# A change to a kernel

A Trainium2 kernel in raw Bass. Each change is traced through the code before it is run; then its result is given, and at the end why.

## The inputs

From the reference program:

~~~python
kernel_name = 'mk_lm_tower_d1_tok_ids768_r4_bb73b2'
~~~

The reference program's inputs, by name, type and shape:

~~~text
x: int32 [64, 128]
L0_tok_emb: float32 [50257, 192]
L0_attn_W_qkv: float32 [192, 4608]
L0_attn_b_qkv: float32 [4608]
L0_attn_W_proj: float32 [1536, 192]
L0_attn_b_proj: float32 [192]
L0_ffn_switch_w: float32 [192, 8]
L0_ffn_switch_b: float32 [8]
L0_ffn_w1: float32 [8, 192, 768]
L0_ffn_b1: float32 [8, 768]
L0_ffn_w2: float32 [8, 768, 192]
L0_ffn_b2: float32 [8, 192]
~~~

## The kernel

This version passes the check below. Parts that the changes do not touch are left out, as marked.

~~~python
from contextlib import ExitStack
import concourse.bass as bass
from concourse import mybir
ALU = mybir.AluOpType
ACT = mybir.ActivationFunctionType
AX = mybir.AxisListType
F32 = mybir.dt.float32
F16 = mybir.dt.float16
BF16 = mybir.dt.bfloat16
I32 = mybir.dt.int32
U16 = mybir.dt.uint16
U8 = mybir.dt.uint8
P = 128
B, T = 64, 128
N = B * T
D = 192
HEADS = 8
HD = HEADS * D
DH = D // 2
DT = D // 3
TQ = HD // P
GT = T // HEADS
G = N // GT
TG = G // P
CG = P // GT
UNIT = 2
CU = P // UNIT
CHUNKS = (G + 1 + CG - 1) // CG
# ... lines 29 to 33 left out
MS = 4
MU = MS * CG
FILLS = 8
# ... lines 37 to 39 left out
NCOL = 28
TILE = 32
# ... lines 42 to 44 left out
FROM = GT + 4
BIG = FROM + GT
BYTES = BIG + 2
PAY = BYTES + 2 * T
def build(nc, x, emb, w_qkv, b_qkv, w_proj, b_proj, sw, sb_, w1, b1, w2, b2, out):
    ctx = ExitStack()
    with ctx:
        def sb(name, shape, dt=F32):
            return ctx.enter_context(nc.sbuf_tensor(name, shape, dt))
        def sem(name):
            return ctx.enter_context(nc.semaphore(name))
        bx_d = nc.dram_tensor("bx_d", (CHUNKS * P, 2 * D + 3), F32, kind="Internal").ap()
        out_rows = out.rearrange("b t d -> (b t) d")
# ... lines 58 to 64 left out
        XT_R = 11 * HD // 2
        hz = area[:, XT_R + 3 * P:XT_R + 3 * P + D]
# ... lines 67 to 73 stand in the diff
        wsw_s = sb("wsw_s", [DH + 1, 2, E])
        w1_s = sb("w1_s", [DH + 1, 2, E, F])
# ... lines 76 to 81 left out
        ones = sb("ones", [P, P])
# ... lines 83 to 102 left out
        m16 = sb("m16", [P, CHUNKS + 1])
        flags = sb("flags", [P, CHUNKS + 1])
        iota_q8 = sb("iota_q8", [MU, 2])
        slot_of = sb("slot_of", [MU, 4])
        unit_of = sb("unit_of", [MU, HEADS, GT], BF16)
        unit_of_k = sb("unit_of_k", [MU, GT, HEADS], BF16)
        units = sb("units", [MU, HEADS, GT], BF16)
        others = sb("others", [MU, MS, P], BF16)
        sides = sb("sides", [MU, 2, P], BF16)
        nbq = sb("nbq", [MU, 2], BF16)
        q8r = sb("q8r", [MU, 1])
        warm = sb("warm", [1, 1])
# ... lines 115 to 138 left out
        place = sb("place", [P, 1])
# ... lines 140 to 145 left out
        mult = sb("mult", [P, 1])
        cur = sb("cur", [P, NCOL])
# ... lines 148 to 170 left out
        ends = sb("ends", [P, E, SPARE])
        place_s = sb("place_s", [P, 4])
# ... lines 173 to 185 stand in the diff
        p0 = zero0[:, D + 1:D + 2]
        e0 = zero0[:, D + 2:D + 3]
        xp0 = sb("xp0", [P, D])
        dz = sb("dz", [P, D])
        cz = sb("cz", [P, D])
        az = sb("az", [P, D])
        banks = [ctx.enter_context(nc.psum_tensor(f"bank{i}", [P, 512], F32)) for i in range(8)]
        mm = banks[0:4]
        PV_BANK = (1, 3, 0, 2)
        ps_s = banks[4:6]
        ps_t = banks[6]
# ... lines 197 to 203 stand in the diff
        ps_l = ps_m[:, D + 2 * P:D + 2 * P + E]
        ps_z0 = ps_m[:, 0:D + 3]
        ps_c0 = ps_t[:, 2 * GT:2 * GT + D]
# ... lines 207 to 213 stand in the diff
        ps_zl8 = ps_t[:, 2 * P:2 * P + E]
        ps_cum = ps_t[:, 0:E]
        ps_cnt = ps_t[:, E:2 * E]
        ps_o = ps_m[:, 0:D]
# ... lines 218 to 220 left out
        ps_row = ps_t[:, 0:PAY - FROM]
# ... lines 222 to 224 left out
        RB = 8
# ... lines 226 to 240 left out
        at_q = cut(work, 2 * HEADS * P)
        at_k = cut(work, 2 * HEADS * P)
# ... lines 243 to 255 stand in the diff
        xs = cut(area, 2 * SLOTS)[0:DH + 1, :].rearrange("p (h s) -> p h s", h=2)
# ... lines 257 to 279 left out
        bslot_i = cut(area, 1).bitcast(I32)
# ... lines 281 to 284 left out
        zt = work[:, 0:GT * D].rearrange("p (r d) -> p r d", r=GT)
        s_x_in = sem("s_x_in")
        s_wqkv_in = sem("s_wqkv_in")
        s_wproj_in = sem("s_wproj_in")
# ... lines 289 to 292 left out
        s_bqk = sem("s_bqk")
# ... lines 294 to 298 left out
        s_mask = sem("s_mask")
# ... lines 300 to 311 left out
        s_mult = sem("s_mult")
        s_ln = sem("s_ln")
        s_lnm = sem("s_lnm")
        s_sides = sem("s_sides")
# ... lines 316 to 320 left out
        s_tile_mm = sem("s_tile_mm")
        s_act_tiles = sem("s_act_tiles")
        s_dve_tiles = sem("s_dve_tiles")
# ... lines 324 to 329 stand in the diff
        s_p = sem("s_p")
        s_pt_mm = sem("s_pt_mm")
        s_pt = sem("s_pt")
# ... lines 333 to 342 left out
        s_bz = sem("s_bz")
# ... lines 344 to 360 left out
        s_zlog = sem("s_zlog")
# ... lines 362 to 367 stand in the diff
        s_onehot = sem("s_onehot")
# ... lines 369 to 395 left out
        s_zt = sem("s_zt")
# ... lines 397 to 400 left out
        s_az = sem("s_az")
# ... lines 402 to 411 stand in the diff
            sp.sem_inc(s_yo_act, 2)
# ... lines 413 to 419 stand in the diff
            for h in range(2):
                sp.dma_start(wqk_s[DT * h:DT * (h + 1), :, :], w_qkv[:, h * HD:(h + 1) * HD].rearrange("(c p) n -> p c n", c=3)).then_inc(s_wqkv_in, 16)
            sp.wait_ge(s_moved, 16)
            sp.dma_start(w1_s[0:DH, 1, :, :], w1[:, DH:D, :].rearrange("e p f -> p e f")).then_inc(s_w1_in, 16)
            for h in range(2):
                sp.dma_start(w1_s[DH:DH + 1, h, :, :], b1.rearrange("(o e) f -> o e f", o=1)).then_inc(s_w1_in, 16)
            sp.dma_start(b2_s[:, :], b2).then_inc(s_w2_in, 16)
            sp.wait_ge(s_counts, 1)
            n = sp.value_load(counts_i[0:1, 0:1], min_val=1, max_val=CHUNKS)
            with sp.Fori(0, n) as c:
                for i in range(2):
                    sp.wait_ge(s_dve_tiles, c * 11 + 2 * i + 2)
                    sp.sem_inc(s_sp_steps, 1)
                    for j in (2 * i, 2 * i + 1, 2 * i + 4, 2 * i + 5):
# ... lines 434 to 444 stand in the diff
                sp.wait_ge(s_yo_mm, j * 4 + 4)
                sp.sem_inc(s_sp_steps, 1)
                sp.dma_start(bx[:, :], bx_d[bass.ds(j * P, P), :]).then_inc(s_cur_in, 16)
            sp.wait_ge(s_cur_in, n * 16 + 16)
            sp.sem_inc(s_sp_steps, 1)
            sp.wait_ge(s_fill_out, 16 * FILLS)
            sp.nop()
        @block.gpsimd
        def _(pool):
# ... lines 454 to 534 left out
            for k in range(1, MS):
                pool.tensor_scalar(slot_of[:, 2:3], slot_of[:, 0:1], float(CG * k), None, ALU.is_ge)
                pool.drain()
                pool.tensor_tensor(slot_of[:, 1:2], slot_of[:, 1:2], slot_of[:, 2:3], ALU.add)
                pool.drain()
            pool.tensor_scalar(slot_of[:, 2:3], slot_of[:, 1:2], -float(CG), None, ALU.mult)
            pool.drain()
# ... lines 542 to 548 stand in the diff
            pool.tensor_scalar(unit_of_k[:, :, :], unit_of_k[:, :, :], -1.0, 1.0, ALU.mult, ALU.add)
            pool.drain()
# ... lines 551 to 562 stand in the diff
                pool.tensor_scalar(s[:, 9:10], s[:, 7:8], EPS, None, ALU.add)
                pool.drain()
                pool.tensor_tensor(s[:, 8:9], s[:, 9:10], minus_half[:, :], ALU.pow).then_inc(s_dev, 1)
            pool.wait_ge(s_counts, 1)
            n = pool.value_load(counts_i[0:1, 0:1], min_val=1, max_val=CHUNKS)
            with pool.Fori(0, n) as c:
# ... lines 569 to 575 stand in the diff
                                        bounds_check=4 * G - 1, oob_is_err=False).then_inc(s_moved, 16)
            pool.wait_ge(s_w2_in, 16 * (FC + 1))
            with pool.Fori(0, n) as j:
                pool.wait_ge(s_extra, j + 1)
                pool.sem_inc(s_pool_steps, 1)
                for t in range(SPARE):
                    e = pool.value_load(extra_i[0:1, t:t + 1], min_val=0, max_val=E - 1)
                    last = pool.tensor_copy(w2_x[:, t, :, :], w2_s[:, :, bass.ds(e, 1), :].rearrange("p f e d -> p f (e d)"))
                last.then_inc(s_w2_x, 1)
                pool.wait_ge(s_yo_act, j * 2 + 2)
# ... lines 586 to 605 stand in the diff
                pool.wait_ge(s_yo_dve, n * 2 + i + 1)
                pool.sem_inc(s_pool_steps, 1)
                chunk_out(i)
            pool.wait_ge(s_moved, n * 48 + 32)
            pool.sem_inc(s_pool_steps, 1)
            pool.wait_ge(s_z_out, 32)
            pool.nop()
        @block.scalar
        def _(se):
            se.dma_start(bqk_in[:, :], b_qkv[0:2 * HD].rearrange("(t p) -> t p", p=P)).then_inc(s_bqkv_in, 16)
            se.dma_start(bv_s[0:1, :], b_qkv[2 * HD:3 * HD].rearrange("(o n) -> o n", o=1)).then_inc(s_bqkv_in, 16)
            se.dma_start(b96_in, b_qkv.rearrange("(j p) -> j p", p=DH)).then_inc(s_bqkv_in, 16)
            se.dma_start(v8, b_qkv[2 * HD:3 * HD].rearrange("(j p) -> j p", p=D)).then_inc(s_bqkv_in, 16)
# ... lines 619 to 636 left out
            se.activation(z8[:, 0:8], ps_z8, ACT.Exp, bias=z8[:, 19:20]).then_inc(s_p8, 1)
            se.wait_ge(s_p8_mm, 1)
            se.activation(z8[:, 8:16], ps_p8, ACT.Copy, scale=1.0 / (TILE * float(D) ** 0.5)).then_inc(s_p8t, 1)
# ... lines 640 to 649 stand in the diff
            se.copy(xz[:, :], ps_za).then_inc(s_za, 1)
            se.wait_ge(s_zb_mm, 1)
            se.activation(hz[:, :], ps_zb, ACT.Identity, accum_out=za[:, 0:1])
# ... lines 653 to 655 left out
            se.activation(xz[:, :], hz[:, :], ACT.Square, bias=za[:, 1:2], accum_out=za[:, 2:3]).then_inc(s_zvar, 1)
            se.wait_ge(s_xz_mm, 1)
# ... lines 658 to 665 stand in the diff
                se.wait_ge(s_rows_mm, c + 1)
                se.copy(rowp[:, :], ps_from).then_inc(s_rowp, 1)
# ... lines 668 to 698 stand in the diff
                se.sem_inc(s_act_steps, 1)
                se.dma_start(bx_d[bass.ds(c * P, P), :], bx[:, :]).then_inc(s_bx_out, 16)
# ... lines 701 to 703 left out
            def gelu(j, g):
                for i in range(2):
                    se.wait_ge(s_h_mm, j * 6 + 2 * g + i + 1)
                    se.activation(hg[:, g % 2, 384 * i:384 * (i + 1)], mm[2 * (g % 2) + i][:, 0:384], ACT.Gelu).then_inc(s_hg, 1)
            def hidden_turned(j, g, parts):
                for i in range(parts):
                    se.wait_ge(s_ht_mm, j * 6 + 2 * g + i + 1)
                    se.copy(ht[:, 3 * i:3 * i + 3, :].rearrange("p f s -> p (f s)"), ps_s[i][:, 0:384]).then_inc(s_ht_act, 1)
# ... lines 712 to 715 left out
            with se.Fori(0, n) as j:
                se.activation(warm[:, :], ones[0:1, 0:1], ACT.Gelu)
                se.wait_ge(s_xs_mm, j + 1)
                se.copy(xs[0:DH, 0, :], ps_s[0][0:DH, 0:SLOTS]).then_inc(s_xs_act, 1)
                se.wait_ge(s_extra, j + 1)
                se.sem_inc(s_act_steps, 1)
# ... lines 722 to 728 left out
                out_stored(j, 0)
# ... lines 730 to 736 stand in the diff
                    se.copy(yo[:, 4 * i * D:(4 * i + 2) * D], mm[2 * i][:, 0:2 * D]).then_inc(s_yo_act, 1)
            se.nop()
        @block.tensor
        def _(pe):
# ... lines 741 to 747 left out
            pe.transpose(ps_b96, b96_in, ident[0:6 * HEADS, 0:6 * HEADS]).then_inc(s_b96_mm, 1)
# ... lines 749 to 752 left out
            pe.transpose(ps_bqk, bqk_in[:, :], ident[0:2 * TQ, 0:2 * TQ]).then_inc(s_bqk_mm, 1)
            for i in range(4):
                pe.matmul(mm[i][:, 0:384], ones[0:1, :], bv_s[0:1, 384 * i:384 * (i + 1)], start=True, stop=True).then_inc(s_bv_mm, 1)
# ... lines 756 to 771 stand in the diff
            pe.matmul(ps_zb, ones[0:1, :], bproj_s[0:1, :], start=True, stop=False)
            pe.matmul(ps_zb, ones[:, :], xz, start=False, stop=True).then_inc(s_zb_mm, 1)
            pe.wait_ge(s_consts, 1)
            pe.wait_ge(s_xz, 1)
            turn_rows(xz, ps_t[:, 0:P], ps_t[:, P:2 * P]).then_inc(s_xz_mm, 1)
            pe.wait_ge(s_xzt, 1)
            pe.matmul(ps_zl8, xft[:, 0, :], wsw_s[:, 0, :], start=True, stop=False)
            pe.matmul(ps_zl8, xft[0:DH, 1, :], wsw_s[0:DH, 1, :], start=False, stop=True).then_inc(s_zlog_mm, 1)
            pe.wait_ge(s_zlog, 1)
# ... lines 781 to 789 left out
            def run_idle(k, bank=mm[3]):
                for i in range(k):
                    pe.matmul(bank[:, :], ones_h[:, :], pay[:, :, :].rearrange("p t k -> p (t k)")[:, 0:512], start=True, stop=True)
# ... lines 793 to 798 left out
            with pe.Fori(0, n) as c:
# ... lines 800 to 823 left out
                lower, upper = slice(0, DT), slice(DT, P)
                for i in range(2):
                    vs = slice(384 * i, 384 * (i + 1))
                    for t in range(3):
                        a_ = pe.matmul(mm[i][:, 0:384], xt_r[lower, t, :], wv_s[lower, t, vs], start=t == 0, stop=t == 2)
                        b_ = pe.matmul(mm[2 + i][:, 0:384], xt_r[upper, t, :], wv_s[upper, t, vs], start=t == 0, stop=t == 2)
                    a_.then_inc(s_tile_mm, 1)
                    b_.then_inc(s_tile_mm, 1)
                pe.wait_ge(s_xt, c * 2 + 2)
# ... lines 833 to 839 stand in the diff
                        for t in range(3):
                            a_ = pe.matmul(mm[y % 2][:, os], wqk_s[lower, t, fs], xt[lower, t, :], start=t == 0, stop=t == 2)
                            b_ = pe.matmul(mm[2 + y % 2][:, os], wqk_s[upper, t, fs], xt[upper, t, :], start=t == 0, stop=t == 2)
                    a_.then_inc(s_tile_mm, 1)
                    b_.then_inc(s_tile_mm, 1)
                pe.wait_ge(s_sides, c + 1)
# ... lines 846 to 863 stand in the diff
                    for g in range(4 * half, 4 * half + 4):
                        last = pe.transpose(ps_t[:, P * (g % 4):P * (g % 4 + 1)], ex[:, g, :], ident[:, :])
                    last.then_inc(s_pt_mm, 1)
                pe.wait_ge(s_v_moved, c * 128 + 256)
                for i in range(4):
# ... lines 869 to 886 stand in the diff
                turn_rows(xf, ps_x, ps_x2).then_inc(s_xft_mm, 1)
                pe.wait_ge(s_xft, c + 1)
                pe.matmul(ps_l, xft[:, 0, :], wsw_s[:, 0, :], start=True, stop=False)
                pe.matmul(ps_l, xft[0:DH, 1, :], wsw_s[0:DH, 1, :], start=False, stop=True).then_inc(s_l_mm, 1)
# ... lines 891 to 899 left out
            def first_of(g, t, h, i):
                k_ = DH + h
# ... lines 902 to 993 left out
        def _(dve):
            def then(ins):
                dve.drain()
# ... lines 997 to 1030 left out
            for w in (4, 2, 1):
                a, b_ = RB - 2 * w, RB - w
# ... lines 1033 to 1047 left out
            dve.tensor_scalar(cls[:, 2, :], cnt, 0.0, None, ALU.is_equal).then_inc(s_cls, 1)
# ... lines 1049 to 1056 left out
            dve.tensor_tensor(pos4[:, :, :].rearrange("p t r -> p (t r)"), ibase[:, :], lagm[:, :], ALU.subtract)
            then(dve.scalar_tensor_tensor(out=plc[:, :, :], in0=plc[:, :, :], scalar=-1.0, in1=m4[:, :, :], op0=ALU.add, op1=ALU.mult))
            dve.tensor_tensor(pay[:, :, 0:GT], pos4[:, :, :], m4[:, :, :], ALU.mult)
# ... lines 1060 to 1068 stand in the diff
            dve.tensor_copy(pay[:, :, RANKZ], rank[:, 2, :])
            then(dve.tensor_scalar(tot_i[:, 1:2], tot_i[:, 0:1], 1016, None, ALU.bitwise_and))
# ... lines 1071 to 1079 left out
            def norm(dst, src_, s, count):
                then(dve.bn_stats(s[:, 0:6], src_))
                dve.bn_aggr(s[:, 6:8], s[:, 0:6]).then_inc(s_var, 1)
                dve.wait_ge(s_dev, count)
                return dve.tensor_scalar(dst, src_, s[:, 6:7], s[:, 8:9], ALU.subtract, ALU.mult)
# ... lines 1085 to 1094 stand in the diff
                for t in range(TG):
                    dve.tensor_scalar(pick[:, t, :], iota_ru[:, :], ab[:, t:t + 1], None, ALU.is_equal)
                    dve.tensor_scalar(pick2[:, t, :], iota_rb[:, :], ab[:, TG + t:TG + t + 1], None, ALU.is_equal)
# ... lines 1098 to 1107 left out
                then(dve.scalar_tensor_tensor(out=zpos[:, :], in0=ps_row[:, 0:GT], scalar=place[:, :], in1=rowp[:, 0:GT], op0=ALU.is_equal, op1=ALU.mult,
                                              accum_out=pos[:, :]))
                then(dve.scalar_tensor_tensor(out=zid[:, :], in0=iota_c[:, :, :].rearrange("p a i -> p (a i)"), scalar=pos[:, :], in1=ps_row[:, BYTES - FROM:PAY - FROM],
# ... lines 1111 to 1137 stand in the diff
                dve.wait_ge(s_xt_mm, c + 1)
                dve.tensor_copy(xt_r.rearrange("p t (r g) -> p t g r", g=CG), ps_xt.rearrange("p (t g r) -> p t g r", t=3, g=CG)).then_inc(s_xt, 1)
# ... lines 1140 to 1142 left out
                for k, i in enumerate((0, 2, 1, 3)):
                    dve.wait_ge(s_tile_mm, c * 14 + k + 1)
                    vs = slice(384 * i, 384 * (i + 1))
# ... lines 1146 to 1175 stand in the diff
                norm(xf, h1[:, :], st2, c * 2 + 2).then_inc(s_xf, 1)
                dve.wait_ge(s_xft_mm, c + 1)
# ... lines 1178 to 1181 left out
                dve.tensor_scalar(rt[:, 24:32], ps_l, rt[:, 0:1], float(E), ALU.is_lt, ALU.mult).then_inc(s_lmax, 1)
# ... lines 1183 to 1185 left out
                dve.tensor_scalar(onehot[:, :], iota_f[:, 0:E], cur[:, 1:2], None, ALU.is_equal).then_inc(s_route, 1)
# ... lines 1187 to 1199 left out
                then(dve.scalar_tensor_tensor(out=spill8[:, :], in0=spill[:, 0:E, SPARE - 1], scalar=1.0, in1=onehot[:, :], op0=ALU.mult, op1=ALU.mult,
                                              accum_out=jump))
# ... lines 1202 to 1205 left out
                for t in range(SPARE):
                    then(dve.scalar_tensor_tensor(out=over_t[:, :, 0], in0=spill8[:, :], scalar=E - 2 + t + 0.5, in1=ones[:, 0:E], op0=ALU.is_lt, op1=ALU.mult,
                                                  accum_out=cur[:, 25 + t:26 + t]))
# ... lines 1209 to 1214 left out
            zrow = cur[:, 8:8 + GT]
            pb, rb, gb, sb_t = (ps_t[:, P * i:P * (i + 1)] for i in range(4))
            def paired(a):
# ... lines 1218 to 1224 stand in the diff
                dve.tensor_copy(paired(z_out), halves(zrow))
                dve.memset(ahead, 0.0)
                then(dve.tensor_tensor_scan(zinc, over(ones[:, 0:1], [GT]), zrow, 0.0, ALU.mult, ALU.add))
                dve.tensor_tensor(zexc, zinc, zrow, ALU.subtract)
                dve.wait_ge(s_xs_mm, j + 1)
                dve.tensor_copy(xs[:, 1, :], ps_s[1][0:DH + 1, 0:SLOTS]).then_inc(s_xs_dve, 1)
                dve.wait_ge(s_turn_mm, j + 1)
                dve.tensor_scalar(turned_e, rb[0:E, :], pcol[0:E, :], None, ALU.is_equal).then_inc(s_onehot, 1)
# ... lines 1233 to 1293 left out
                then(dve.scalar_tensor_tensor(out=zsel, in0=iota_f[0:GT, :], scalar=whole[0:GT, :], in1=zl_row[:, :], op0=ALU.is_equal, op1=ALU.mult,
                                              accum_out=sc[0:GT, 18:19]))
# ... lines 1296 to 1337 left out
~~~

## The check

Each version is built for the chip and then run in the instruction-level simulator with its race detector on. The run must end, and the outputs must be finite and agree with the reference within bounds. A version can fail by a data race, a semaphore race, a deadlock, NaN or inf, wrong values, a read of memory that it has not written, or a refusal by the build. The simulator fills memory that was never written with NaN and refuses most reads of bytes that still belong to an earlier tile.

## Change 1, to the kernel above

~~~diff
--- before.py
+++ after.py
@@ -67,7 +67,7 @@
         v8 = hz[0:HEADS, :]
         xz = area[:, XT_R + 3 * P + D:XT_R + 3 * P + 2 * D]
         xt_r = area[:, XT_R:XT_R + 3 * P].rearrange("p (t a) -> p t a", t=3)
-        wproj_s = sb("wproj_s", [DH, 2 * HEADS, D])
+        wproj_s = sb("wproj_s", [P, TQ, D])
         bproj_s = sb("bproj_s", [1, D])
         bqk_in = sb("bqk_in", [2 * TQ, P])
         bqk = sb("bqk", [P, 2, TQ])
@@ -173,13 +173,13 @@
         extra_i = sb("extra_i", [1, SPARE], I32)
         sm = sb("sm", [P, 4, CG])
         lnm = sb("lnm", [P, 4])
-        lnrow = sb("lnrow", [1, P])
+        lnrow = sb("lnrow", [P, P])
         zero0 = sb("zero0", [P, D + 3])
         bz = sb("bz", [P, D])[:, :]
         b96_in = h1[0:6 * HEADS, 0:DH]
         b96 = sb("b96", [DH, 6 * HEADS])
         z8 = sb("z8", [HEADS, 20])
-        ot8 = sb("ot8", [DH, 2 * HEADS])
+        ot8 = sb("ot8", [P, TQ])
         za = sb("za", [P, 32])
         minus_one = sb("minus_one", [P, 1])
         x0 = zero0[:, 0:D]
@@ -197,7 +197,7 @@
         ps_m = banks[7]
         ps_y = ps_m[:, 0:D]
         ps_xt = ps_t[:, 0:3 * P]
-        ps_lnrow = ps_t[0:1, 3 * P:4 * P]
+        ps_lnrow = ps_t[DT:DT + 1, 3 * P:4 * P]
         ps_bqk = ps_s[1][:, 0:2 * TQ]
         ps_x = ps_m[:, D:D + P]
         ps_x2 = ps_m[:, D + P:D + 2 * P]
@@ -207,7 +207,7 @@
         ps_b96 = ps_t[0:DH, 384:432]
         ps_z8 = ps_t[0:HEADS, 432:440]
         ps_p8 = ps_t[0:HEADS, 440:448]
-        ps_o8 = ps_t[0:DH, 448:464]
+        ps_o8 = ps_t[:, 448:448 + TQ]
         ps_za = ps_t[:, 0:D]
         ps_zb = ps_t[:, D:2 * D]
         ps_xz = ps_t[0:DH, 0:2 * P]
@@ -243,13 +243,17 @@
         q_hi = at_q[:, 0:HEADS * P].rearrange("p (g j r) -> p g j r", g=CG, j=HEADS)
         q_lo = at_q[0:DT, HEADS * P:2 * HEADS * P].rearrange("p (g j r) -> p g j r", g=CG, j=HEADS)
         k_hi = at_k[:, 0:HEADS * P].rearrange("p (g r j) -> p g j r", g=CG, j=HEADS)
+        q_lo_1 = at_q[0:DT + 1, HEADS * P:2 * HEADS * P].rearrange("p (g j r) -> p g j r", g=CG, j=HEADS)
+        q_row = at_q[DT:DT + 1, HEADS * P:2 * HEADS * P]
+        k_row = at_k[DT:DT + 1, HEADS * P:2 * HEADS * P].rearrange("p (g r j) -> p g r j", g=CG, j=HEADS)
         k_lo = at_k[0:DT, HEADS * P:2 * HEADS * P].rearrange("p (g r j) -> p g j r", g=CG, j=HEADS)
         vn = cut(work, HD)
         VP = used[0]
         vp = cut(work, CG * D).rearrange("p (g v) -> p g v", g=CG)
         ex = cut(work, CG * P).rearrange("p (g l) -> p g l", g=CG)
         pt = at_k[:, 0:CG * P].rearrange("p (g l) -> p g l", g=CG)
-        ot = at_q[0:DH, :].rearrange("p (h j t) -> p h j t", h=2, j=HEADS)
+        ot = at_q[:, 0:TQ * P].rearrange("p (t a) -> p t a", t=TQ)
+        ot_by = at_q[:, 0:TQ * P].rearrange("p (m k g r) -> p k g m r", m=HEADS // 2, k=3, g=CG)
         used[0] = 0
         hg = cut(area, 2 * F).rearrange("p (a f) -> p a f", a=2)
         ht = cut(area, F).rearrange("p (f s) -> p f s", f=FC)
@@ -324,6 +328,7 @@
         s_v_moved = sem("s_v_moved")
         s_lnrow_mm = sem("s_lnrow_mm")
         s_lnrow = sem("s_lnrow")
+        s_q_row = sem("s_q_row")
         s_s_mm = sem("s_s_mm")
         s_max = sem("s_max")
         s_exp = sem("s_exp")
@@ -362,6 +367,7 @@
         s_zmax = sem("s_zmax")
         s_zexp = sem("s_zexp")
         s_fill_out = sem("s_fill_out")
+        s_filled = sem("s_filled")
         s_cur = sem("s_cur")
         s_cur_in = sem("s_cur_in")
         s_turn_mm = sem("s_turn_mm")
@@ -402,10 +408,12 @@
         s_z_out = sem("s_z_out")
         s_sp_steps = sem("s_sp_steps")
         s_pool_steps = sem("s_pool_steps")
+        s_dve_steps = sem("s_dve_steps")
         block = ctx.enter_context(nc.Block())
         @block.sync
         def _(sp):
             sp.sem_inc(s_v_moved, 128)
+            sp.sem_inc(s_filled, 1)
             sp.sem_inc(s_bx_out, 16)
             sp.sem_inc(s_pt, 1)
             sp.sem_inc(s_cur_in, 16)
@@ -413,7 +421,7 @@
             sp.sem_inc(s_yo_dve, 2)
             sp.dma_start(x_i[0:B, :], x).then_inc(s_x_in, 16)
             sp.dma_start(x_i[B:2 * B, :], x).then_inc(s_x_in, 16)
-            sp.dma_start(wproj_s[:, :, :], w_proj.rearrange("(j p) d -> p j d", p=DH)).then_inc(s_wproj_in, 16)
+            sp.dma_start(wproj_s[:, :, :], w_proj.rearrange("(t p) d -> p t d", p=P)).then_inc(s_wproj_in, 16)
             for h in range(2):
                 sp.dma_start(wv_s[DT * h:DT * (h + 1), :, :],
                              w_qkv[:, 2 * HD + h * HD // 2:2 * HD + (h + 1) * HD // 2].rearrange("(c p) n -> p c n", c=3)).then_inc(s_wqkv_in, 16)
@@ -434,11 +442,14 @@
                         sp.dma_start(bass.AP(work, VP + j * WORK, [[CG * WORK, GT], [D, CG], [1, D]]), vn[:, j * D:(j + 1) * D]).then_inc(s_v_moved, 16)
             for f in range(FC):
                 sp.dma_start(w2_s[:, f, :, :], w2.rearrange("e (c p) d -> c p e d", p=P)[f]).then_inc(s_w2_in, 16)
-            sp.wait_ge(s_bz, 1)
+            sp.wait_ge(s_bz, n)
+            sp.sem_inc(s_sp_steps, 1)
             for i in range(FILLS):
                 rows = N // FILLS
                 sp.dma_start(out_rows[i * rows:(i + 1) * rows, :].rearrange("(p r) d -> p r d", p=P),
                              bz.rearrange("p (r d) -> p r d", r=1).to_broadcast([P, rows // P, D])).then_inc(s_fill_out, 16)
+            sp.wait_ge(s_fill_out, 16 * FILLS)
+            sp.sem_inc(s_filled, CHUNKS)
             sp.wait_ge(s_bx_out, n * 16 + 16)
             sp.sem_inc(s_sp_steps, 1)
             with sp.Fori(0, n) as j:
@@ -542,7 +553,7 @@
             pool.tensor_tensor(slot_of[:, 3:4], slot_of[:, 0:1], slot_of[:, 2:3], ALU.add)
             pool.drain()
             pool.tensor_scalar(units[:, :, :], unit_of[:, :, :], slot_of[:, 3:4], None, ALU.is_equal)
-            pool.tensor_scalar(others[:, :, :], others[:, :, :], slot_of[:, 1:2], -1e30, ALU.is_equal, ALU.mult)
+            pool.tensor_scalar(others[:, :, :], others[:, :, :], slot_of[:, 1:2], 1e30, ALU.is_equal, ALU.mult)
             pool.drain()
             pool.tensor_scalar(unit_of_k[:, :, :], unit_of_k[:, :, :], slot_of[:, 3:4], None, ALU.is_equal)
             pool.drain()
@@ -551,12 +562,6 @@
             pool.tensor_tensor(others[:, :, :], others[:, :, :],
                                unit_of_k[:, :, :].rearrange("p (o k) j -> p o (k j)", o=1).to_broadcast([MU, MS, P]), ALU.mult)
             pool.drain().then_inc(s_mask, 1)
-            pool.wait_ge(s_zexp, 1)
-            pool.tensor_tensor(za[:, 6:7], za[:, 5:6], minus_one[:, :], ALU.pow)
-            pool.drain()
-            pool.tensor_scalar(bz[:, :], xz[:, :], za[:, 6:7], None, ALU.mult)
-            pool.drain()
-            pool.tensor_tensor(bz[:, :], bz[:, :], hz[:, :], ALU.add).then_inc(s_bz, 1)
             def deviation(s, count):
                 pool.wait_ge(s_var, count)
                 pool.sem_inc(s_pool_steps, 1)
@@ -569,7 +574,16 @@
                 pool.wait_ge(s_id, c + 1)
                 pool.sem_inc(s_pool_steps, 1)
                 pool.indirect_dma_start(emb_t[:, :], None, emb, bass.IndirectOffsetOnAxis(ap=idi[:, 0:1], axis=0)).then_inc(s_moved, 16)
+                pool.memset(q_row, -1.0).then_inc(s_q_row, 1)
+                pool.drain()
                 deviation(st, c * 2 + 1)
+                pool.wait_ge(s_zexp, c + 1)
+                pool.sem_inc(s_pool_steps, 1)
+                pool.tensor_tensor(za[:, 6:7], za[:, 5:6], minus_one[:, :], ALU.pow)
+                pool.drain()
+                pool.tensor_scalar(xp0[:, :], xz[:, :], za[:, 6:7], None, ALU.mult)
+                pool.drain()
+                pool.tensor_tensor(bz[:, :], xp0[:, :], hz[:, :], ALU.add).then_inc(s_bz, 1)
                 deviation(st2, c * 2 + 2)
             def chunk_out(i):
                 pool.indirect_dma_start(out_parts, bass.IndirectOffsetOnAxis(ap=slot_i[:, i:i + 1], axis=0), yo[:, 4 * i * D:4 * (i + 1) * D], None,
@@ -586,20 +600,22 @@
                 pool.sem_inc(s_pool_steps, 1)
                 pool.wait_ge(s_yo_dve, j * 2 + 2)
                 pool.sem_inc(s_pool_steps, 1)
-                pool.wait_ge(s_fill_out, 16 * FILLS)
+                pool.wait_ge(s_filled, j + 1)
+                pool.sem_inc(s_pool_steps, 1)
                 chunk_out(0)
                 chunk_out(1)
+            pool.wait_ge(s_fill_out, 16 * FILLS)
             pool.wait_ge(s_az, n)
             pool.sem_inc(s_pool_steps, 1)
-            pool.tensor_copy(zt[:, :, :], az[:, :].rearrange("p (r d) -> p r d", r=1).to_broadcast([P, GT, D])).then_inc(s_zt, 1)
-            pool.wait_ge(s_zt, 1)
             pool.wait_ge(s_zslot, n)
+            pool.sem_inc(s_pool_steps, 1)
+            pool.indirect_dma_start(out_rows, bass.IndirectOffsetOnAxis(ap=bslot_i[0:GT, 0:1], axis=0),
+                                    az[0:GT, :], None, bounds_check=N - 1, oob_is_err=False).then_inc(s_z_out, 16)
+            pool.wait_ge(s_zt, n)
             pool.sem_inc(s_pool_steps, 1)
             pool.indirect_dma_start(out_groups, bass.IndirectOffsetOnAxis(ap=zslot_i[:, 0:1], axis=0),
                                     zt[:, :, :].rearrange("p r d -> p (r d)"), None,
                                     bounds_check=G - 1, oob_is_err=False).then_inc(s_z_out, 16)
-            pool.indirect_dma_start(out_rows, bass.IndirectOffsetOnAxis(ap=bslot_i[0:GT, 0:1], axis=0),
-                                    az[0:GT, :], None, bounds_check=N - 1, oob_is_err=False).then_inc(s_z_out, 16)
             for i in range(2):
                 pool.wait_ge(s_yo_act, n * 2 + i + 1)
                 pool.sem_inc(s_pool_steps, 1)
@@ -640,10 +656,12 @@
             se.wait_ge(s_o8_mm, 1)
             se.copy(ot8[:, :], ps_o8).then_inc(s_o8, 1)
             se.wait_ge(s_bqk_mm, 1)
-            se.copy(bqk[:, :, :].rearrange("p w t -> p (w t)"), ps_bqk).then_inc(s_bqk, 1)
+            se.activation(bqk[:, 0, :], ps_bqk[:, 0:TQ], ACT.Copy, scale=-1.0)
+            se.copy(bqk[:, 1, :], ps_bqk[:, TQ:2 * TQ]).then_inc(s_bqk, 1)
             for i in range(4):
                 se.wait_ge(s_bv_mm, i + 1)
                 se.copy(bv_s[:, 384 * i:384 * (i + 1)], mm[i][:, 0:384]).then_inc(s_bv, 1)
+            se.activation(warm[:, :], ones[0:1, 0:1], ACT.Ln)
             se.wait_ge(s_wproj_in, 16)
             se.dma_start(w1_s[0:DH, 0, :, :], w1[:, 0:DH, :].rearrange("e p f -> p e f")).then_inc(s_w1_in, 16)
             se.wait_ge(s_za_mm, 1)
@@ -658,8 +676,6 @@
             se.copy(xft[0:DH, :, :].rearrange("p h t -> p (h t)"), ps_xz).then_inc(s_xzt, 1)
             se.wait_ge(s_zlog_mm, 1)
             se.copy(za[:, 8:16], ps_zl8).then_inc(s_zlog, 1)
-            se.wait_ge(s_zmax, 1)
-            se.activation(za[:, 24:32], za[:, 8:16], ACT.Exp, bias=za[:, 23:24], accum_out=za[:, 5:6]).then_inc(s_zexp, 1)
             se.wait_ge(s_counts, 1)
             n = se.value_load(counts_i[0:1, 0:1], min_val=1, max_val=CHUNKS)
             with se.Fori(0, n) as c:
@@ -668,31 +684,41 @@
                 se.wait_ge(s_mult, c + 1)
                 se.activation(lnm[:, 2:3], lnm[:, 0:1], ACT.Ln).then_inc(s_ln, 1)
                 se.wait_ge(s_lnrow_mm, c + 1)
-                se.copy(lnrow[:, :], ps_lnrow).then_inc(s_lnrow, 1)
-                for w, dst in enumerate((q_lo, k_lo)):
+                se.copy(lnrow[DT:DT + 1, :], ps_lnrow).then_inc(s_lnrow, 1)
+                se.drain()
+                se.copy(k_row, lnrow[DT:DT + 1, :].rearrange("p (g r j) -> p g r j", g=CG, j=1).to_broadcast([1, CG, GT, HEADS]))
+                se.wait_ge(s_zmax, c + 1)
+                se.activation(za[:, 24:32], za[:, 8:16], ACT.Exp, bias=za[:, 23:24], accum_out=za[:, 5:6]).then_inc(s_zexp, 1)
+                for w, (dst, sign) in enumerate(((q_lo, -1.0), (k_lo, 1.0))):
                     se.wait_ge(s_tile_mm, c * 14 + 5 + w)
                     for m in range(4):
                         last = se.activation(dst[:, :, 2 * m, :], mm[2 * w][0:DT, P * m:P * (m + 1)].rearrange("p (g r) -> p g r", g=CG),
-                                             ACT.Identity, bias=bqk[0:DT, w, 3 * m:3 * m + 1])
+                                             ACT.Identity, bias=bqk[0:DT, w, 3 * m:3 * m + 1], scale=sign)
                     last.then_inc(s_act_tiles, 1)
-                se.wait_ge(s_tile_mm, c * 14 + 9)
+                se.wait_ge(s_tile_mm, c * 14 + 8)
                 for m in range(4):
-                    last = se.activation(q_hi[:, :, 2 * m + 1, :], mm[0][:, P * m:P * (m + 1)].rearrange("p (g r) -> p g r", g=CG),
-                                         ACT.Identity, bias=bqk[:, 0, 3 * m + 2:3 * m + 3])
+                    last = se.activation(k_lo[:, :, 2 * m + 1, :], mm[3][DT:P, P * m:P * (m + 1)].rearrange("p (g r) -> p g r", g=CG),
+                                         ACT.Identity, bias=bqk[DT:P, 1, 3 * m + 1:3 * m + 2])
+                last.then_inc(s_act_tiles, 1)
+                se.wait_ge(s_tile_mm, c * 14 + 10)
+                for m in range(4):
+                    last = se.activation(k_hi[:, :, 2 * m + 1, :], mm[2][:, P * m:P * (m + 1)].rearrange("p (g r) -> p g r", g=CG),
+                                         ACT.Identity, bias=bqk[:, 1, 3 * m + 2:3 * m + 3])
                 last.then_inc(s_act_tiles, 1)
                 for half in range(2):
                     se.wait_ge(s_max, c * 2 + half + 1)
                     for g in range(4 * half, 4 * half + 4):
                         last = se.activation(ex[:, g, :], ps_s[half][:, P * (g % 4):P * (g % 4 + 1)], ACT.Exp, bias=sm[:, 1, g:g + 1],
-                                             accum_out=sm[:, 2, g:g + 1] if half == 0 else None)
+                                             scale=-1.0, accum_out=sm[:, 2, g:g + 1])
                     last.then_inc(s_exp, 1)
                 for half in range(2):
                     se.wait_ge(s_pt_mm, c * 2 + half + 1)
-                    se.copy(pt[:, 4 * half:4 * half + 4, :].rearrange("p g a -> p (g a)"), ps_t[:, :]).then_inc(s_pt, 1)
+                    se.activation(pt[:, 4 * half:4 * half + 4, :].rearrange("p g a -> p (g a)"), ps_t[:, :], ACT.Copy, scale=float(D) ** -0.5).then_inc(s_pt, 1)
                 for i in range(2):
                     se.wait_ge(s_tile_mm, c * 14 + 11 + 2 * i)
-                    se.copy(ot[:, 0, :, 64 * i:64 * i + 64].rearrange("p j (g r) -> p g j r", r=GT),
-                            mm[PV_BANK[2 * i]][0:DH, :].rearrange("p (g j r) -> p g j r", g=4, j=HEADS)).then_inc(s_act_tiles, 1)
+                    out_of = mm[PV_BANK[2 * i]][:, :].rearrange("p (g m e r) -> p e g m r", g=4, e=2, r=GT)
+                    se.copy(ot_by[:, 0, 4 * i:4 * i + 4], out_of[:, 0])
+                    se.copy(ot_by[DT:P, 1, 4 * i:4 * i + 4], out_of[0:DT, 1]).then_inc(s_act_tiles, 1)
                 se.wait_ge(s_lmax, c + 1)
                 se.activation(rt[:, 8:16], ps_l, ACT.Exp, bias=rt[:, 1:2], accum_out=rt[:, 2:3]).then_inc(s_lexp, 1)
                 se.wait_ge(s_bx, c + 1)
@@ -730,7 +756,11 @@
                 hidden_turned(j, 1, 2)
                 out_stored(j, 1)
                 hidden_turned(j, 2, 1)
+                se.wait_ge(s_az, j + 1)
+                az_row = az[:, :].rearrange("p (r d) -> p r d", r=1)
+                se.copy(zt[:, 0:8, :], az_row.to_broadcast([P, 8, D]))
                 out_stored(j, 2)
+                se.copy(zt[:, 8:GT, :], az_row.to_broadcast([P, GT - 8, D])).then_inc(s_zt, 1)
                 se.wait_ge(s_moved, n * 16 + j * 32 + 32)
                 for i in range(2):
                     se.wait_ge(s_yo_mm, j * 4 + 2 * i + 1)
@@ -756,16 +786,18 @@
             pe.wait_ge(s_p8, 1)
             pe.transpose(ps_p8, z8[:, 0:8], ident[0:HEADS, 0:HEADS]).then_inc(s_p8_mm, 1)
             pe.wait_ge(s_p8t, 1)
-            for h in range(2):
-                last = pe.matmul(ps_o8[:, HEADS * h:HEADS * (h + 1)], v8[:, DH * h:DH * (h + 1)], z8[:, 8:16], start=True, stop=True)
+            even, odd = z8[:, 8:16:2], z8[:, 9:16:2]
+            pe.matmul(ps_o8[:, 0:TQ:3], v8[:, 0:P], even, start=True, stop=True)
+            pe.matmul(ps_o8[0:DT, 1:TQ:3], v8[:, P:D], even, start=True, stop=True)
+            pe.matmul(ps_o8[DT:P, 1:TQ:3], v8[:, 0:DT], odd, start=True, stop=True)
+            last = pe.matmul(ps_o8[:, 2:TQ:3], v8[:, DT:D], odd, start=True, stop=True)
             last.then_inc(s_o8_mm, 1)
             pe.wait_ge(s_o8, 1)
             pe.wait_ge(s_wproj_in, 16)
-            for k in range(HEADS // 2):
+            for k in range(TQ // 4):
                 for t in range(4):
-                    j, h = 2 * k + t // 2, t % 2
-                    last = pe.matmul(ps_za[TILE * t:TILE * (t + 1), :], ot8[:, HEADS * h + j:HEADS * h + j + 1].to_broadcast([DH, TILE]), wproj_s[:, 2 * j + h, :],
-                                     start=k == 0, stop=k == HEADS // 2 - 1)
+                    last = pe.matmul(ps_za[TILE * t:TILE * (t + 1), :], ot8[:, 4 * k + t:4 * k + t + 1].to_broadcast([P, TILE]), wproj_s[:, 4 * k + t, :],
+                                     start=k == 0, stop=k == TQ // 4 - 1)
             last.then_inc(s_za_mm, 1)
             pe.wait_ge(s_small_in, 48)
             pe.wait_ge(s_za, 1)
@@ -833,7 +865,7 @@
                 for y in range(3):
                     pe.wait_ge(s_dve_tiles, c * 11 + 2 * y + 2)
                     if y == 2:
-                        pe.wait_ge(s_act_tiles, c * 5 + 2)
+                        pe.wait_ge(s_act_tiles, c * 6 + 2)
                     for m in range(4):
                         fs = slice(P * (3 * m + y), P * (3 * m + y + 1))
                         os = slice(P * m, P * (m + 1))
@@ -846,18 +878,16 @@
                 for half in range(2):
                     pe.matmul(ps_s[half][:, :], sides[:, half, :], others[:, :, :].rearrange("p s n -> p (s n)"), start=True, stop=False,
                               skip_group_check=True)
-                    pe.matmul(ps_s[half][:, :], ones[0:1, :], lnrow[:, :].rearrange("p (g r j) -> p g r j", g=CG, j=1)[:, 4 * half:4 * half + 4].to_broadcast([1, 4, GT, HEADS]),
-                              start=False, stop=False, skip_group_check=True)
-                run_idle(4, ps_m)
-                pe.wait_ge(s_act_tiles, c * 5 + 3)
+                pe.wait_ge(s_q_row, c + 1)
+                pe.wait_ge(s_act_tiles, c * 6 + 4)
                 pe.wait_ge(s_dve_tiles, c * 11 + 9)
                 for half in range(2):
-                    for h, (q_, k_) in enumerate(((q_hi, at_k[:, 0:HEADS * P]), (q_lo, at_k[0:DT, HEADS * P:2 * HEADS * P]))):
+                    for h, (q_, k_) in enumerate(((q_hi, at_k[:, 0:HEADS * P]), (q_lo_1, at_k[0:DT + 1, HEADS * P:2 * HEADS * P]))):
                         for g in range(4 * half, 4 * half + 4):
                             last = pe.matmul(ps_s[half][:, P * (g % 4):P * (g % 4 + 1)], q_[:, g, :, :].rearrange("p j r -> p (j r)"),
                                              k_[:, P * g:P * (g + 1)], start=False, stop=h == 1, skip_group_check=True)
                     last.then_inc(s_s_mm, 1)
-                run_idle(12)
+                run_idle(9)
                 for half in range(2):
                     pe.wait_ge(s_p, c * 2 + half + 1)
                     pe.wait_ge(s_pt, c * 2 + half + 1)
@@ -869,18 +899,15 @@
                     gq, half = i // 2, i % 2
                     pe.wait_ge(s_pt, c * 2 + gq + 2)
                     for g in range(4 * gq, 4 * gq + 4):
-                        last = pe.matmul(mm[PV_BANK[i]][0:DH, P * (g % 4):P * (g % 4 + 1)],
-                                         vp[:, g, half * DH:(half + 1) * DH], pt[:, g, :], start=True, stop=True)
+                        last = pe.matmul(mm[PV_BANK[i]][:, P * (g % 4):P * (g % 4 + 1)], vp[:, g, DT * half:DT * half + P], pt[:, g, :], start=True, stop=True)
                     last.then_inc(s_tile_mm, 1)
                 pe.wait_ge(s_wproj_in, 16)
                 pe.wait_ge(s_small_in, 48)
-                pe.wait_ge(s_act_tiles, c * 5 + 5)
+                pe.matmul(ps_y, ones[0:1, :], bproj_s[0:1, :], start=True, stop=False)
+                pe.wait_ge(s_act_tiles, c * 6 + 6)
                 pe.wait_ge(s_dve_tiles, c * 11 + 11)
-                pe.matmul(ps_y, ones[0:1, :], bproj_s[0:1, :], start=True, stop=False)
-                for j in range(HEADS):
-                    for half in range(2):
-                        last = pe.matmul(ps_y, ot[:, half, j, :], wproj_s[:, 2 * j + half, :],
-                                         start=False, stop=j == HEADS - 1 and half == 1)
+                for t in range(TQ):
+                    last = pe.matmul(ps_y, ot[:, t, :], wproj_s[:, t, :], start=False, stop=t == TQ - 1)
                 last.then_inc(s_y_mm, 1)
                 run_idle(11)
                 pe.wait_ge(s_xf, c + 1)
@@ -1060,9 +1087,6 @@
             dve.scalar_tensor_tensor(out=pay[:, :, FROM:FROM + GT], in0=plc[:, :, :], scalar=1.0, in1=cnt_r, op0=ALU.add, op1=ALU.add)
             rank = ps_rank.rearrange("p (a t) -> p a t", a=3)
             tot = ps_s[0]
-            dve.wait_ge(s_zlog, 1)
-            then(dve.tensor_reduce(za[:, 22:23], za[:, 8:16], AX.X, ALU.max))
-            dve.tensor_scalar(za[:, 23:24], za[:, 22:23], -1.0, None, ALU.mult).then_inc(s_zmax, 1)
             dve.wait_ge(s_rank_mm, 1)
             dve.scalar_tensor_tensor(out=ab[:, 0:TG], in0=rank[:, 0, :], scalar=float(UNIT), in1=clf[:, 0, :], op0=ALU.add, op1=ALU.mult)
             then(dve.tensor_scalar(tot_i[:, 0:1], tot[:, 0:1], float(CG), None, ALU.add))
@@ -1085,10 +1109,10 @@
             def turned(dst):
                 return dve.tensor_copy(dst[0:DH, :, :], ps_m[0:DH, D:D + 2 * P].rearrange("p (h t) -> p h t", h=2))
             lower, upper = slice(0, DT), slice(DT, P)
-            def biased(dst, src_, b_):
+            def biased(dst, src_, b_, w):
                 k_ = src_.shape[0]
-                return dve.tensor_tensor(dst.rearrange("p g j r -> p j g r"), src_.rearrange("p (j g r) -> p j g r", j=4, g=CG),
-                                         b_.rearrange("p (j o u) -> p j o u", o=1, u=1).to_broadcast([k_, 4, CG, GT]), ALU.add)
+                return dve.tensor_tensor(dst.rearrange("p g j r -> p j g r"), b_.rearrange("p (j o u) -> p j o u", o=1, u=1).to_broadcast([k_, 4, CG, GT]),
+                                         src_.rearrange("p (j g r) -> p j g r", j=4, g=CG), ALU.add if w else ALU.subtract)
             dve.wait_ge(s_bqk, 1)
             dve.wait_ge(s_consts, 1)
             with dve.Fori(0, n) as c:
@@ -1111,27 +1135,30 @@
                                               op0=ALU.is_equal, op1=ALU.mult, accum_out=idf[:, :]))
                 dve.tensor_copy(idi[:, :], idf[:, :]).then_inc(s_id, 1)
                 zrow = cur[:, 8:8 + GT]
+                then(dve.tensor_scalar(zrow, ps_row[:, 0:GT], place[:, :], None, ALU.is_equal))
                 dve.tensor_scalar(match[:, :], pos[:, :], 0.0, None, ALU.is_gt)
-                dve.tensor_scalar(zrow, ps_row[:, 0:GT], place[:, :], None, ALU.is_equal)
+                then(dve.tensor_reduce(cur[:, 3:4], zrow, AX.X, ALU.add))
+                then(dve.tensor_scalar(mult[:, :], cur[:, 3:4], m16[:, bass.ds(c, 1)], None, ALU.add))
+                dve.tensor_scalar(lnm[:, 0:1], mult[:, :], 1.0, None, ALU.max).then_inc(s_mult, 1)
+                dve.tensor_scalar(lnm[:, 1:2], mult[:, :], 0.5, -1e30, ALU.is_lt, ALU.mult)
+                dve.wait_ge(s_mask, 1)
+                then(dve.tensor_scalar(nbq[:, :], iota_q8[:, :], q8r[:, :], None, ALU.is_lt))
+                dve.wait_ge(s_ln, c + 1)
+                dve.tensor_tensor(lnm[:, 3:4], lnm[:, 1:2], lnm[:, 2:3], ALU.add).then_inc(s_lnm, 1)
+                dve.tensor_tensor(sides[:, :, :], units[:, :, :].rearrange("p (o j) k -> p o (j k)", o=1).to_broadcast([MU, 2, P]),
+                                  nbq[:, :].rearrange("p (q o) -> p q o", o=1).to_broadcast([MU, 2, P]), ALU.mult).then_inc(s_sides, 1)
                 dve.tensor_copy(cur[:, 2:3], rowp[:, GID:GID + 1])
                 dve.tensor_copy(cur[:, 4:5], rowp[:, RANKZ:RANKZ + 1])
                 dve.scalar_tensor_tensor(out=cur[:, 5:6], in0=rowp[:, KIND:KIND + 1], scalar=us1, in1=us0, op0=ALU.mult, op1=ALU.add)
                 then(dve.tensor_scalar(cur[:, 6:7], rowp[:, KIND:KIND + 1], inner, 1.0, ALU.mult, ALU.add))
                 dve.tensor_copy(cur[:, 7:8], flags[:, bass.ds(c, 1)])
                 dve.tensor_tensor(cur[:, 6:7], cur[:, 6:7], rowp[:, GID:GID + 1], ALU.mult)
-                then(dve.tensor_reduce(cur[:, 3:4], zrow, AX.X, ALU.add))
-                then(dve.tensor_scalar(mult[:, :], cur[:, 3:4], m16[:, bass.ds(c, 1)], None, ALU.add))
-                dve.tensor_scalar(lnm[:, 0:1], mult[:, :], 1.0, None, ALU.max).then_inc(s_mult, 1)
-                dve.tensor_scalar(lnm[:, 1:2], mult[:, :], 0.5, -1e30, ALU.is_lt, ALU.mult)
-                dve.wait_ge(s_mask, 1)
-                then(dve.tensor_scalar(nbq[:, :], iota_q8[:, :], q8r[:, :], None, ALU.is_lt))
-                dve.tensor_tensor(sides[:, :, :], units[:, :, :].rearrange("p (o j) k -> p o (j k)", o=1).to_broadcast([MU, 2, P]),
-                                  nbq[:, :].rearrange("p (q o) -> p q o", o=1).to_broadcast([MU, 2, P]), ALU.mult).then_inc(s_sides, 1)
                 dve.wait_ge(s_zl_mm, c + 1)
                 dve.tensor_copy(zl[:, :], ps_zl)
                 dve.tensor_copy(zl_row[:, :], ps_zrow)
-                dve.wait_ge(s_ln, c + 1)
-                dve.tensor_tensor(lnm[:, 3:4], lnm[:, 2:3], lnm[:, 1:2], ALU.add).then_inc(s_lnm, 1)
+                dve.wait_ge(s_zlog, 1)
+                then(dve.tensor_reduce(za[:, 22:23], za[:, 8:16], AX.X, ALU.max))
+                dve.tensor_scalar(za[:, 23:24], za[:, 22:23], -1.0, None, ALU.mult).then_inc(s_zmax, 1)
                 dve.wait_ge(s_moved, c * 16 + 16)
                 then(dve.tensor_scalar(h_cur[:, :], emb_t[:, :], match[:, :], None, ALU.mult))
                 norm(xn[:, :], h_cur[:, :], st, c * 2 + 1).then_inc(s_xn, 1)
@@ -1146,30 +1173,28 @@
                     dve.tensor_tensor(vn[:, vs], mm[i][:, 0:384], bv_s[:, vs], ALU.add).then_inc(s_dve_tiles, 1)
                 for w, dst in enumerate((q_hi, k_hi)):
                     dve.wait_ge(s_tile_mm, c * 14 + 5 + w)
-                    biased(dst[lower, :, 0:HEADS:2, :], mm[2 * w][upper, :], bqk[upper, w, 0:TQ:3]).then_inc(s_dve_tiles, 1)
-                for w, (hi, lo) in enumerate(((q_hi, q_lo), (k_hi, k_lo))):
-                    dve.wait_ge(s_tile_mm, c * 14 + 7 + w)
-                    biased(hi[upper, :, 0:HEADS:2, :], mm[2 * w + 1][lower, :], bqk[lower, w, 1:TQ:3])
-                    biased(lo[:, :, 1:HEADS:2, :], mm[2 * w + 1][upper, :], bqk[upper, w, 1:TQ:3]).then_inc(s_dve_tiles, 1)
-                dve.wait_ge(s_tile_mm, c * 14 + 10)
-                biased(k_hi[:, :, 1:HEADS:2, :], mm[2][:, :], bqk[:, 1, 2:TQ:3]).then_inc(s_dve_tiles, 1)
+                    biased(dst[lower, :, 0:HEADS:2, :], mm[2 * w][upper, :], bqk[upper, w, 0:TQ:3], w).then_inc(s_dve_tiles, 1)
+                dve.wait_ge(s_tile_mm, c * 14 + 7)
+                biased(q_hi[upper, :, 0:HEADS:2, :], mm[1][lower, :], bqk[lower, 0, 1:TQ:3], 0)
+                biased(q_lo[:, :, 1:HEADS:2, :], mm[1][upper, :], bqk[upper, 0, 1:TQ:3], 0).then_inc(s_dve_tiles, 1)
+                dve.wait_ge(s_tile_mm, c * 14 + 8)
+                biased(k_hi[upper, :, 0:HEADS:2, :], mm[3][lower, :], bqk[lower, 1, 1:TQ:3], 1).then_inc(s_dve_tiles, 1)
+                dve.wait_ge(s_tile_mm, c * 14 + 9)
+                biased(q_hi[:, :, 1:HEADS:2, :], mm[0][:, :], bqk[:, 0, 2:TQ:3], 0).then_inc(s_dve_tiles, 1)
                 for half in range(2):
                     gs = slice(4 * half, 4 * half + 4)
                     dve.wait_ge(s_s_mm, c * 2 + half + 1)
-                    then(dve.tensor_reduce(sm[:, 0, gs], ps_s[half][:, :].rearrange("p (g l) -> p g l", g=4), AX.X, ALU.max))
-                    dve.tensor_scalar(sm[:, 1, gs], sm[:, 0, gs], -1.0, None, ALU.mult).then_inc(s_max, 1)
+                    dve.tensor_reduce(sm[:, 1, gs], ps_s[half][:, :].rearrange("p (g l) -> p g l", g=4), AX.X, ALU.min).then_inc(s_max, 1)
                 for half in range(2):
                     gs = slice(4 * half, 4 * half + 4)
                     dve.wait_ge(s_exp, c * 2 + half + 1)
-                    if half == 1:
-                        then(dve.tensor_reduce(sm[:, 2, gs], ex[:, gs, :], AX.X, ALU.add))
-                    then(dve.tensor_scalar(sm[:, 3, gs], sm[:, 2, gs], 1e-30, float(D) ** 0.5, ALU.max, ALU.mult))
-                    then(dve.reciprocal(sm[:, 3, gs], sm[:, 3, gs]))
+                    then(dve.reciprocal(sm[:, 3, gs], sm[:, 2, gs]))
                     dve.tensor_tensor(ex[:, gs, :], ex[:, gs, :], over(sm[:, 3, gs].rearrange("p (g o) -> p g o", o=1), [4, P]), ALU.mult).then_inc(s_p, 1)
                 for i in range(2):
                     dve.wait_ge(s_tile_mm, c * 14 + 12 + 2 * i)
-                    dve.tensor_copy(ot[:, 1, :, 64 * i:64 * i + 64].rearrange("p j (g r) -> p g j r", r=GT),
-                                    mm[PV_BANK[2 * i + 1]][0:DH, :].rearrange("p (g j r) -> p g j r", g=4, j=HEADS)).then_inc(s_dve_tiles, 1)
+                    out_of = mm[PV_BANK[2 * i + 1]][:, :].rearrange("p (g m e r) -> p e g m r", g=4, e=2, r=GT)
+                    dve.tensor_copy(ot_by[:, 2, 4 * i:4 * i + 4], out_of[:, 1])
+                    dve.tensor_copy(ot_by[lower, 1, 4 * i:4 * i + 4], out_of[upper, 0]).then_inc(s_dve_tiles, 1)
                 dve.wait_ge(s_y_mm, c + 1)
                 then(dve.tensor_tensor(h1[:, :], h_cur[:, :], ps_y, ALU.add))
                 dve.wait_ge(s_bx_out, c * 16 + 16)
@@ -1218,7 +1243,8 @@
                 return a.rearrange("p (r h) -> p h r", h=2)
             def halves(a):
                 return a.rearrange("p (h r) -> p h r", h=2)
-            dve.wait_ge(s_bz, 1)
+            dve.wait_ge(s_bz, n)
+            dve.sem_inc(s_dve_steps, 1)
             with dve.Fori(0, n) as j:
                 dve.tensor_scalar(extra_i[:, :], cur[0:1, 25:25 + SPARE], float(E - 1), None, ALU.min).then_inc(s_extra, 1)
                 dve.tensor_copy(v_h, lead)
~~~

### Trace

1. Hunks, in order.
- `wproj_s` becomes [128,12,192], `lnrow` [128,128], `ot8` [128,12].
- `ps_lnrow` moves to partition 64 of bank 6. `ps_o8` becomes 128x12.
- New views are `q_lo_1`, `q_row`, `k_row` and a 12-tile `ot`/`ot_by`.
- New semaphores are `s_q_row`, `s_filled`, `s_dve_steps`.
- SP: new `wproj_s` layout, fill waits `s_bz` at n, then raises `s_filled`.
- Pool: `others` turns positive; `bz` moves into the chunk loop; `q_row` memset; `s_filled` wait; zt is no longer built here.
- ACT: `bqk` negated for q, Ln warm, `k_row` copy, zexp in the loop, six tile steps, Exp at scale -1, zt copies.
- PE: new o8/za matmuls, K=65 scores, full-height PV, 12 projection matmuls, idle runs changed.
- DVE: zmax moved into the loop, the mult/lnm chain moved up, `biased` with a sign, min in place of max, new `ot` copies.

2. Constants: GT=16, CG=8, HD=1536, TQ=12, DT=64, G=512, CHUNKS=65. `wproj_s` takes 12*192=2304 words per partition against 3072. `lnrow` keeps 128 words per partition. Space does not grow materially.

3. o8 and za. `z8[:, 8:16:2]` gives four even heads and `z8[:, 9:16:2]` four odd ones; `ps_o8[:, 0:TQ:3]` has four columns. For pair m, features 384m..384m+383 form tiles 3m (even 0:128), 3m+1 (even 128:192 over odd 0:64) and 3m+2 (odd 64:192). The four matmuls fill exactly those, each element once. za then takes tile `4k+t` for k<3 in quadrant t, K=128, so all 12 tiles are summed. Values agree.

4. Sign of the scores. `bqk[:,0]` is -b, ACT gives -q-b through `scale=sign`, and DVE computes `b_ - src_` = -b-q for w=0. K keeps its sign. `others` is +1e30, and q_row(-1)*k_row(ln) = -ln, so PSUM holds the negated score throughout. `ALU.min` gives -max, and Exp(-ps + min) = exp(s-max), whose sum is at least 1. That covers the loss of the 1e-30 clamp. The sqrt(D) division moves to the pt copy, `scale=float(D) ** -0.5`.

5. Is row 64 of the K=65 operands written before the read? `pool.memset(q_row, -1.0).then_inc(s_q_row, 1)` meets `pe.wait_ge(s_q_row, c + 1)`. `k_row` is copied by ACT ahead of tile steps 1..4, after `se.drain()` behind the lnrow copy; PE waits for `c * 6 + 4`. ACT is strict FIFO, so step 4 covers it.
`k_row` views 8*16*8=1024 words, matching columns 1024..2047.

6. Does `ot` destroy `q_row`? `ot` spans columns 0..1535 and `q_row` 1024..2047 of partition 64, so it does; the memset runs every chunk. For c=1 it waits `s_id`=2, which DVE raises after waiting `s_y_mm`=1 in trip 0, so the projection's reads of `ot` have ended. `pt` uses `at_k` columns 0..1023 and never touches `k_row`.

7. Tile counts. DVE: v 4, low q/k 6, q upper 7, k upper 8, q_hi odd 9, ot 11. ACT: q_lo 1, k_lo 2, k_lo odd 3, k_hi odd 4, ot 6. PE incs: v 4, y=0 5/6, y=1 7/8, y=2 9/10, PV 11..14. ACT reads mm[3] at 8 and mm[2] at 10; DVE reads mm[0] at 9. At c=1 the thresholds are 6+4=10 and 11+9=20, at c=64 they are 388 and 713; all match. The y==2 overwrite of mm[0]/mm[2] waits DVE 6 and ACT 2, the last readers.

8. Bank conflict on mm[3]? ACT reads partitions 64..127 while DVE reads 0..63 of the same bank. The Trainium skill's PSUM page says accesses in different 32-partition quadrants of one bank run clean. PV uses banks 1,3,0,2; ACT drains 1 and 0, DVE 3 and 2. `run_idle(9)` writes mm[3] after ACT 4 and DVE 9, so its readers are gone.

9. PV layout. Half 0 yields features 0..127, half 1 64..191. ACT puts half 0 even into k=0 and odd rows 0:64 into k=1 partitions 64:128. DVE puts half 1 odd into k=2 and even rows 64:128 into k=1 lower. Tiles come out as in step 3, and the writers are disjoint. `ps_y`'s bias matmul moves before the waits, with no other bank 7 matmul until the tiles are added.

10. `bz` in the loop. zmax (DVE) precedes the wait for `s_moved`; ACT zexp follows k_row; Pool waits `s_zexp` c+1 between st and st2. No cycle: nothing before zmax on DVE needs Pool's st. Reuse of `za`: DVE's next zmax follows `s_dev` at 2c+2, which Pool raises after its bz step, and `s_exp`, which ACT raises after zexp. `xp0` is drained before its read. DVE's second loop begins after `s_bz` n, so xp0 and area are not overwritten early by DVE.

11. The fill. `sp.sem_inc(s_filled, 1)` lets j=0 through with no fill complete. Is that chunk_out a real write? At j=0 `s_yo_act` and `s_yo_dve` are met by SP's initial 2, so it is the pipeline's empty trip; the last outputs are sent after the loop. The initial `slot_i` is left out. j=1 needs 2, reached only by `sem_inc(s_filled, CHUNKS)` after the fill wait, giving 66, enough for j=64. For n=1 the tail is held by `pool.wait_ge(s_fill_out, 16 * FILLS)`. SP waits `s_bz` n before its second loop, but the first loop needs nothing later from SP.

12. The lnm chain. `lnm[:,1]` is written, then the drained nbq, then read: ordered. The `s_lnm` inc now precedes DVE's read of `ps_zl`/`ps_zrow`, so PE may write `ps_lnrow` in bank 6 at that time. The banks of those two are in left-out lines; no printed line makes this a conflict.

13. zt on ACT. `s_az` j+1 guards the read. DVE's az write in trip j+1 against the second copy in trip j: the ordering DVE lines are left out. The same lines decide whether az comes before anything that needs `out_stored(j, 2)`. Pool's DMA waits `s_zt` n. Whether ACT's new writes of `work` columns 0..3071 meet another second-loop user is not shown.

14. Ln warm reads `ones` after `s_bv_mm`, whose matmuls already used `ones`. DVE's `biased` has one PSUM input, as allowed.

15. No printed line yields a fault. The riskiest new access is the q_row/`ot` overlap, closed by `pe.wait_ge(s_q_row, c + 1)` and the `s_y_mm` to `s_id` chain. Left-over risk is a race in az reuse or at bank 6, neither shown. The forecast is a pass.

Verdict before the run: it passes the check (chance of passing: 70 in 100).

### Result

The version passed the check. It also gave the right result on a Trainium2 chip.

## Why change 1 passed

A near version failed with a data race:

~~~text
RaceCondition: Serialization hazard (Pool instruction with Q7 core 0 writing SBUF partitions 64-79 then Pool instruction with Q7 core 4 writing SBUF partitions 64-79): the earlier instruction is Pool instruction #78 and engine Pool is only synchronized with Pool instructions through #76 when the current instruction issues; two Q7 cores both reading, or both writing, the same 16 SBUF partitions at the same time can corrupt data and hang the Pool engine (seen on trn2 hardware). Make the Pool engine wait for the earlier instruction's completion before it issues the current one.
Earlier instruction:
[cut]
~~~

From that version to this one:

~~~diff
--- before.py
+++ after.py
@@ -576,4 +576,5 @@
                 pool.indirect_dma_start(emb_t[:, :], None, emb, bass.IndirectOffsetOnAxis(ap=idi[:, 0:1], axis=0)).then_inc(s_moved, 16)
                 pool.memset(q_row, -1.0).then_inc(s_q_row, 1)
+                pool.drain()
                 deviation(st, c * 2 + 1)
                 pool.wait_ge(s_zexp, c + 1)
@@ -661,4 +662,5 @@
                 se.wait_ge(s_bv_mm, i + 1)
                 se.copy(bv_s[:, 384 * i:384 * (i + 1)], mm[i][:, 0:384]).then_inc(s_bv, 1)
+            se.activation(warm[:, :], ones[0:1, 0:1], ACT.Ln)
             se.wait_ge(s_wproj_in, 16)
             se.dma_start(w1_s[0:DH, 0, :, :], w1[:, 0:DH, :].rearrange("e p f -> p e f")).then_inc(s_w1_in, 16)
@@ -675,5 +677,4 @@
             se.wait_ge(s_zlog_mm, 1)
             se.copy(za[:, 8:16], ps_zl8).then_inc(s_zlog, 1)
-            se.activation(warm[:, :], ones[0:1, 0:1], ACT.Ln)
             se.wait_ge(s_counts, 1)
             n = se.value_load(counts_i[0:1, 0:1], min_val=1, max_val=CHUNKS)
@@ -1156,4 +1157,7 @@
                 dve.tensor_copy(zl[:, :], ps_zl)
                 dve.tensor_copy(zl_row[:, :], ps_zrow)
+                dve.wait_ge(s_zlog, 1)
+                then(dve.tensor_reduce(za[:, 22:23], za[:, 8:16], AX.X, ALU.max))
+                dve.tensor_scalar(za[:, 23:24], za[:, 22:23], -1.0, None, ALU.mult).then_inc(s_zmax, 1)
                 dve.wait_ge(s_moved, c * 16 + 16)
                 then(dve.tensor_scalar(h_cur[:, :], emb_t[:, :], match[:, :], None, ALU.mult))
~~~

The place that decides is the new `pool.memset(q_row, -1.0).then_inc(s_q_row, 1)`. `q_row` is `at_q[DT:DT + 1, ...]`, so it starts at partition 64. Cores are counted from the operand's start partition, so core 0 serves partitions 64-79. The next Pool compute instruction is in `deviation`: `pool.tensor_scalar(s[:, 9:10], s[:, 7:8], EPS, ...)`. It starts at partition 0, so there core 4 serves 64-79.

Nothing else printed makes Pool wait for its own memset. `s_q_row` is awaited by PE. `s_var` comes from DVE's `bn_aggr`, which does not depend on the memset.

At this spot the near version lacks only the `pool.drain()`, the one Pool line in the diff. The other hunks move the Ln warm on ACT and add the three zmax lines on DVE, and neither makes Pool wait for its memset. Its message reports core 0 then core 4, both writing partitions 64-79, with Pool synchronized only through #76 while the earlier instruction is #78. The two instructions are cut from the message. The memset's operand starts at partition 64, and that `tensor_scalar` is the only Pool compute instruction between it and the next drain, so these two are the pair that the added drain separates. The rule comes from the message: Pool must wait for the earlier instruction before issuing the current one. The Trainium skill's PSUM page says a drain waits for the engine to go fully idle, which supplies that wait. The skill's GPSIMD page likewise says consecutive Pool instructions are not a barrier between cores.

The trace in hindsight. The decision rested on step 15's summary of the steps before it, with no printed fault found. The trace missed the deciding spot: step 5 treats the memset only towards PE, and the added `pool.drain()` and the two core mappings of partitions 64-79 are never examined. Step 15 calls the `q_row`/`ot` overlap the riskiest access, while the near run failed at the memset's neighbour.

Recounted figures hold: 388 and 713 at c=64, and 66 against 65 for `s_filled`. Step 11 leaves the initial `slot_i` open, step 12 the banks of `ps_zl` and `ps_zrow`, and step 13 the order of az writes, all on left-out lines. The simulator pass shows no race reported there for this test; the chip run shows right values only.

To carry over. When a Pool instruction is added whose operand starts at a partition other than 0, map the cores from that start, compare with its neighbours on Pool, and look for a drain or completion wait between them; a semaphore awaited only by another engine does not by itself supply one.
